# A change to a kernel

A Trainium2 kernel in raw Bass. Each change is traced through the code before it is run; then its result is given, and at the end why.

## The inputs

From the reference program:

~~~python
kernel_name = 'mk_xattn_ffn_d1_seqx_r4_3c2c3c'
~~~

The reference program's inputs, by name, type and shape:

~~~text
x: float32 [16, 256, 256]
ctx_1024: float32 [16, 256, 256]
L0_xattn_ifgate_w: float32 [16, 768]
L0_xattn_ifgate_b: float32 [16]
L0_xattn_outnorm_w: float32 [256]
L0_ffn_w1_w: float32 [1024, 256]
L0_ffn_w1_s: float32 [1024]
L0_ffn_w2_w: float32 [1024, 256]
L0_ffn_w2_s: float32 [1024]
L0_ffn_h1_w: float32 [1024, 1024]
L0_ffn_h1_s: float32 [1024]
L0_ffn_h2_w: float32 [1024, 1024]
L0_ffn_h2_s: float32 [1024]
L0_ffn_w3_w: float32 [256, 1024]
L0_ffn_w3_s: float32 [256]
~~~

## The kernel

This version passes the check below. Parts that the changes do not touch are left out, as marked.

~~~python
from contextlib import ExitStack
import numpy as np
import concourse.bass as bass
from concourse import mybir
ALU = mybir.AluOpType
ACT = mybir.ActivationFunctionType
AX = mybir.AxisListType
F32 = mybir.dt.float32
F32R = mybir.dt.float32r
BF16 = mybir.dt.bfloat16
I32 = mybir.dt.int32
P = 128
BATCH, SEQ, DIM = 16, 256, 256
HEADS, DH = 8, 32
HID = 1024
TILES = SEQ // P
CH = DIM // P
KH = HID // P
ROWGRP = P // DH
DV = DH + 1
CAP = 15.0
SCORE_SCALE = float(1.0 / np.sqrt(DH))
BACKEND_EPS, RMS_EPS, LN_EPS = 5e-05, 1e-06, 1e-05
MASKED = 1e30
RSQRT_SEED = 0x5F3759DF
W = 2
PAIRS = BATCH // W
NT = W * SEQ
Q = W * TILES
BH = W * HEADS
UNIT = 1024
# ... lines 32 to 36 left out
UNITS = UNIT_W3 + KH * DIM // UNIT
COLS = UNITS * UNIT
LOADS = ((0, 2), (0, 2), (1, 2), (1, 2), (1, 1), (1, 3), (2, 4), (2, 4), (3, 2))
LAYERS = 4
GELU = 4
STAGE = 4
RAW = 4
ROW_G, ROW_FLOOR, ROW_CHUNK = 0, 32, 64
ROWS = ROW_CHUNK + BH
GATE_COLS = ROW_FLOOR + BH
ROW_LOW = 64
SPLIT_COLS = ROW_LOW + GATE_COLS
SPLIT_WIDTH = SPLIT_COLS + HEADS
COMPARED_BEFORE_LAST = 6
RSQRT_STEPS = 11
NORM_STEPS = 3 + RSQRT_STEPS
MIX_STEPS = 8 + RSQRT_STEPS + 1
GATE_STEPS = 3
SCAN_STEPS = 6
RESIDUAL_STEPS = 3
MASK_STEPS = W * CH
EXP_STEPS = W * CH
SMAT_STEPS = W * ROWGRP
def build(nc, x, ctx_tok, ctx_t, gate_w, gate_b, outnorm_w, w_cols, scales, w3_s, out):
    with ExitStack() as stack:
        def sb(name, shape, dt=F32):
            return stack.enter_context(nc.sbuf_tensor(name, shape, dt))
        def sem(name):
            return stack.enter_context(nc.semaphore(name))
        x1_kept = nc.dram_tensor("x1_kept", [PAIRS, P, Q, DIM], F32, kind="Internal").ap()
        m_rows = nc.dram_tensor("m_rows", [BH, SEQ], F32, kind="Internal").ap()
# ... lines 68 to 79 left out
        xs = [sb(f"xs{n}", [P, Q, DIM]) for n in range(2)]
# ... lines 81 to 93 left out
        y_tmp = num[:, 0:Q * DIM].rearrange("p (b n) -> p b n", b=W)
        w3s_b = sb("w3s_b", [P, DIM])
# ... lines 96 to 112 left out
        ps_f = stack.enter_context(nc.psum_tensor("ps_f", [P, 4, NT], F32))
        ps_a = stack.enter_context(nc.psum_tensor("ps_a", [P, 4, NT], F32))
# ... lines 115 to 164 left out
        s_far = sem("s_far")
        s_near = sem("s_near")
        s_num = sem("s_num")
        s_mix = sem("s_mix")
        s_resid = sem("s_resid")
        s_x1kept = sem("s_x1kept")
        s_norm2 = sem("s_norm2")
        s_z2 = sem("s_z2")
        s_z2T = sem("s_z2T")
        s_z2hi = sem("s_z2hi")
        s_z2lo = sem("s_z2lo")
        s_ab = sem("s_ab")
        s_silu = sem("s_silu")
        s_hf = sem("s_hf")
        s_hi1 = sem("s_hi1")
        s_lo1 = sem("s_lo1")
        s_mm = sem("s_mm")
        s_gelu = sem("s_gelu")
        s_hi = sem("s_hi")
        s_lo = sem("s_lo")
        s_ymm = sem("s_ymm")
        s_ysc = sem("s_ysc")
        s_y = sem("s_y")
        s_out = sem("s_out")
        def first(j):
            return isinstance(j, int) and j == 0
        def early(j):
            return isinstance(j, int) and j == 1
        def zT(j):
            return work[:, 0:CH] if first(j) else zT_buf[:]
        def ctxT(j):
            return work[:, CH:2 * CH] if first(j) else ctxT_buf[:]
        def spare(j, n):
            return xs[1][:].rearrange("p q d -> p (q d)")[:, n * SEQ:(n + 1) * SEQ]
        def gate_low(j):
            return spare(j, 0)[0:GATE_COLS] if early(j) else decay[0:GATE_COLS, Q * DIM:Q * DIM + SEQ]
        def gate_sum(j):
            return spare(j, 1)[0:GATE_COLS] if early(j) else decay[0:GATE_COLS, Q * DIM + SEQ:Q * DIM + 2 * SEQ]
        def f_row(j):
            return spare(j, 2)[0:BH] if early(j) else state[0:BH, 0:SEQ]
        def m_row(j):
            return spare(j, 3)[0:BH] if early(j) else state[0:BH, SEQ:2 * SEQ]
        def gate_bank(j, n):
            return ps_f[:, n] if early(j) else ps_a[:, n]
        def resident(i):
            return xs[i % 2] if isinstance(i, int) else xs[0]
        def turn_of(i):
            return 2 * i % 4 if isinstance(i, int) else 0
        def reuse(eng, semaphore, value):
            if not (isinstance(value, int) and value <= 0):
                eng.wait_ge(semaphore, value)
        def score_tiles(b):
            return decay[:, b * HEADS * SEQ:(b + 1) * HEADS * SEQ].rearrange("p (c r n) -> p c r n", c=CH, r=ROWGRP)
        def decay_of(b, h, t):
            at = ((b * HEADS + h) * TILES + t) * P
            return decay[:, at:at + P]
        ORDER = [u for n in range(N_W1) for u in (UNIT_W1 + n, UNIT_W2 + n)] + list(range(UNIT_H1, UNITS))
        PER_SLOT = [len(range(n, UNITS, STAGE)) for n in range(STAGE)]
        def weights_in(eng, layer):
            eng.wait_ge(s_wgt[layer], 16 * sum(n == layer for n, _ in LOADS))
        def unit_landed(i, u):
            q = ORDER.index(u)
            return s_unit[q % STAGE], 16 * (PER_SLOT[q % STAGE] * i + q // STAGE + 1)
        def if_general(eng, path):
            eng.wait_ge(s_general, 1)
            with eng.If(eng.value_load(general[0:1, 0:1]) != 0):
                with eng.Fori(0, PAIRS) as i:
                    path(i)
        block = stack.enter_context(nc.Block())
        def raw(n):
            return decay[:, n % RAW * UNIT:(n % RAW + 1) * UNIT]
        def marks(n):
            return z[:].rearrange("p q d -> p (q d)")[:, n % 2 * UNIT // 2:(n % 2 + 1) * UNIT // 2].bitcast(BF16)
        @block.sync
        def _(sp):
            def load_z(j):
                reuse(sp, s_zT, j)
                sp.dma_start(z[:], x[j]).then_inc(s_zin, 16)
            def load_ctxT(j):
                reuse(sp, s_qk, W * j if j > 1 else 0)
                sp.dma_start(ctxT(j), ctx_t[j]).then_inc(s_ctxT[j % 2], 16)
            def load_v(j):
                reuse(sp, s_pv, Q * j)
                reuse(sp, s_kwt, j)
                sp.dma_start(v_aug[:], ctx_tok[j]).then_inc(s_v, 16)
            def load_x(j):
                if early(j):
                    sp.wait_ge(s_scan, SCAN_STEPS * 2)
                    sp.wait_ge(s_mst, 16 * 2)
                reuse(sp, s_out, 16 * (j - 1))
                sp.dma_start(xs[j % 2][:], x[j]).then_inc(s_xin[j % 2], 16)
            def keep_rows(j):
                sp.wait_ge(s_scan, SCAN_STEPS * j + 3)
                for b in range(W):
                    reuse(sp, s_mall[b], 16 * j)
                sp.dma_start(m_rows, m_row(j)).then_inc(s_mst, 16)
            def spread_max(j):
                sp.wait_ge(s_mst, 16 * j + 16)
                reuse(sp, s_pv, Q * j)
                if j:
                    sp.wait_ge(s_mix, MIX_STEPS * (j - 1) + 5)
                for b in range(W):
                    part = slice(b * HEADS, (b + 1) * HEADS)
                    sp.dma_start(decay[:, b * HEADS * SEQ:(b + 1) * HEADS * SEQ].rearrange("p (h t) -> p h t", h=HEADS),
                                 m_rows[part].rearrange("(o h) t -> o h t", o=1).to_broadcast([P, HEADS, SEQ]))\
                      .then_inc(s_mall[b], 16)
            def keep_x1(j):
                sp.wait_ge(s_resid, RESIDUAL_STEPS * (j + 1))
                sp.dma_start(x1_kept[j], xs[j % 2][:]).then_inc(s_x1kept, 16)
            def store(i):
                sp.wait_ge(s_y, W * (i + 1))
                sp.dma_start(out[i], xs[i % 2][:]).then_inc(s_out, 16)
            def load_raw(n):
                if n < RAW:
                    sp.wait_ge(s_mix, MIX_STEPS * PAIRS)
                else:
                    sp.wait_ge(s_inexact, n - RAW + 1)
                sp.dma_start(raw(n), w_cols[:, n * UNIT:(n + 1) * UNIT]).then_inc(s_raw[n % RAW], 16)
            load_z(0)
            sp.dma_start(gw_in, gate_w).then_inc(s_gw, 16)
            load_ctxT(0)
            sp.wait_ge(s_gb0, 1)
            sp.dma_start(gb_in[:], gate_b).then_inc(s_const, 16)
            load_z(1)
            load_ctxT(1)
            load_v(0)
            load_x(0)
            sp.dma_start(gain_b[:], outnorm_w.to_broadcast([P, DIM])).then_inc(s_gain, 16)
            sp.dma_start(scl[:], scales).then_inc(s_layer_const, 16)
            sp.dma_start(w3s_b[:], w3_s.to_broadcast([P, DIM])).then_inc(s_layer_const, 16)
            keep_rows(0)
            spread_max(0)
            keep_rows(1)
            spread_max(1)
            load_v(1)
            load_x(1)
            keep_x1(0)
            for i in range(PAIRS):
                j, g = i + 1, i + 2
                if j < PAIRS and j > 1:
                    load_x(j)
                if g < PAIRS:
                    load_z(g)
                    load_ctxT(g)
                    load_v(g)
                if j < PAIRS:
                    keep_x1(j)
                if g < PAIRS:
                    keep_rows(g)
                    spread_max(g)
                if i == PAIRS - 2:
                    for n in range(COMPARED_BEFORE_LAST + RAW):
                        load_raw(n)
                if i == PAIRS - 1:
                    for n in range(COMPARED_BEFORE_LAST + RAW, UNITS):
                        load_raw(n)
                store(i)
            sp.wait_ge(s_x1kept, 16 * PAIRS)
            sp.wait_ge(s_out, 16 * PAIRS)
            def general_path(i):
                g = PAIRS + i
                sp.wait_ge(s_out, 16 * g)
                sp.sem_inc(s_alone, 1)
                sp.dma_start(xs[0][:], x1_kept[bass.ds(i, 1)].rearrange("b p q d -> (b p) q d")).then_inc(s_x1in, 16)
                for q, u in enumerate(ORDER):
                    if q < STAGE:
                        sp.wait_ge(s_ymm, Q * g)
                    elif q < 2 * STAGE:
                        sp.wait_ge(s_ab, KH * g + (KH // 2 if q < STAGE + 2 else KH))
                    else:
                        sp.wait_ge(s_mm, 2 * KH * g + q - 2 * STAGE + 1)
                    sp.sem_inc(s_alone, 1)
                    sp.dma_start(stage[:, q % STAGE * UNIT:(q % STAGE + 1) * UNIT], w_cols[:, u * UNIT:(u + 1) * UNIT])\
                      .then_inc(s_unit[q % STAGE], 16)
                sp.wait_ge(s_y, W * g + W)
                sp.sem_inc(s_alone, 1)
                sp.dma_start(out[bass.ds(i, 1)].rearrange("b p q d -> (b p) q d"), xs[0][:]).then_inc(s_out, 16)
                sp.wait_ge(s_out, 16 * g + 16)
                sp.sem_inc(s_alone, 1)
            if_general(sp, general_path)
        @block.gpsimd
        def _(pool):
            pool.memset(gb_in[:], 0.0).then_inc(s_gb0, 1)
            def load_weights(loads):
                for n in loads:
                    layer, units = LOADS[n]
                    start = sum(u for _, u in LOADS[:n]) * UNIT
                    part = slice(start, start + units * UNIT)
                    pool.dma_start(wgt[:, part], w_cols[:, part]).then_inc(s_wgt[layer], 16)
            def weigh_keys(j):
                pool.wait_ge(s_ecols, j + 1)
                pool.wait_ge(s_v, 16 * j + 16)
                reuse(pool, s_z2T, j)
                for b in range(W):
                    w = e_cols[:, 0, 1, b * HEADS:(b + 1) * HEADS].rearrange("p (h o) -> p h o", o=1).to_broadcast([P, HEADS, DH])
                    last = pool.tensor_tensor(k_wt[:, b], v_aug[:, b * TILES, :, 0:DH], w, ALU.mult)
                last.then_inc(s_kwt, 1)
            def split_keys_low(j):
                pool.wait_ge(s_keys_hi, j + 1)
                pool.tensor_tensor(keys_lo, ctxT(j), keys_hi.bitcast(F32), ALU.subtract).then_inc(s_keys_lo, 1)
            def split_normed_low(j):
                pool.wait_ge(s_zhi, j + 1)
                pool.tensor_tensor(normed_lo, zT(j), normed_hi.bitcast(F32), ALU.subtract).then_inc(s_zlo, 1)
# ... lines 368 to 397 left out
            def general_path(i):
                pool.sem_inc(s_alone, 1)
            if_general(pool, general_path)
        @block.scalar
        def _(act):
            def split_keys(j):
                act.wait_ge(s_ctxT[j % 2], 16 * (j // 2) + 16)
                reuse(act, s_gate, j)
                if j >= 2:
                    act.wait_ge(s_mm, 2 * KH * (j - 2) + KH)
                act.activation(keys_hi, ctxT(j), ACT.Copy).then_inc(s_keys_hi, 1)
            def take_zT(j):
                act.wait_ge(s_zT, j + 1)
                source = ps_f[:, 0:CH] if early(j) else ps_a[:, 0:CH]
                act.activation(zT(j), source, ACT.Copy).then_inc(s_zTe, 1)
                reuse(act, s_gate, j)
                if j >= 2:
                    act.wait_ge(s_mm, 2 * KH * (j - 2) + KH)
                act.activation(normed_hi, source, ACT.Copy).then_inc(s_zhi, 1)
            def take_gate_low(j):
                act.wait_ge(s_gate, j + 1)
                act.activation(gate_low(j), gate_bank(j, 2)[ROW_LOW:SPLIT_COLS, 0:SEQ], ACT.Copy).then_inc(s_gate_low, 1)
            def soft_cap(j):
                act.wait_ge(s_gate_sum, j + 1)
                act.activation(rows[0:GATE_COLS], gate_sum(j), ACT.Tanh, bias=gb[:], scale=1.0 / CAP).then_inc(s_gact, 1)
            def softplus(j):
                act.preload_act_table_set("natural_log_exp_and_others")
                act.wait_ge(s_gact, GATE_STEPS * j + 1)
                if j >= 2:
                    act.wait_ge(s_num, j)
                act.activation(f_row(j), rows[ROW_FLOOR:GATE_COLS], ACT.Exp, scale=-CAP).then_inc(s_gact, 1)
                act.wait_ge(s_gact, GATE_STEPS * j + 2)
                act.activation(f_row(j), f_row(j), ACT.Ln, bias=1.0).then_inc(s_gact, 1)
            def take_cols(j):
                act.wait_ge(s_colT, j + 1)
                reuse(act, s_mask, MASK_STEPS * j)
                act.activation(cols[:].rearrange("p t r -> p (t r)"), gate_bank(j, 2)[:, SEQ:SEQ + TILES * ROWS], ACT.Copy)\
                   .then_inc(s_cols, 1)
            def decay_cols(j):
                act.wait_ge(s_cols, j + 1)
                reuse(act, s_num, j)
                for k, r0 in enumerate((ROW_FLOOR, ROW_CHUNK)):
                    last = act.activation(e_cols[:, :, k, :], cols[:, :, r0:r0 + BH], ACT.Exp)
                last.then_inc(s_ecols, 1)
            def decays(j):
                for n in range(EXP_STEPS):
                    act.wait_ge(s_mask, MASK_STEPS * j + n + 1)
                    part = decay[:, n * ROWGRP * SEQ:(n + 1) * ROWGRP * SEQ]
                    act.activation(part, part, ACT.Exp, scale=-1.0).then_inc(s_exp, 1)
            def take_near(j):
                act.wait_ge(s_pv, Q * j + W)
                dst = num[:].rearrange("p (b t e) -> p b t e", b=W, t=TILES)[:, :, 0]
                act.activation(dst, ps_a[:, 2:4, 0:HEADS * DV], ACT.Copy).then_inc(s_near, 1)
            def take_z2T(j):
                act.wait_ge(s_z2T, j + 1)
                act.activation(z2_hi, ps_a[:, 0:CH], ACT.Copy).then_inc(s_z2hi, 1)
            def silu(i, m):
                bank = (turn_of(i) + 2 * m) % 4
                act.wait_ge(s_ab, KH * i + m + 1)
                act.activation(work[:, m % 2], ps_f[:, bank], ACT.Silu, scale=scl[:, 0, m:m + 1]).then_inc(s_silu, 1)
            def hi_1(i, m):
                act.wait_ge(s_hf, KH * i + m + 1)
                act.activation(h_hi[0][:, m], work[:, 2 + m % 2], ACT.Copy).then_inc(s_hi1, 1)
            def gelu(i, layer, m):
# ... lines 462 to 465 left out
                else:
                    act.wait_ge(s_lo, n - GELU + 1)
                act.activation(work[:, m % GELU], ps_f[:, (turn_of(i) + m) % 4], ACT.Gelu,
                               scale=scl[:, 2 + layer, m:m + 1]).then_inc(s_gelu, 1)
# ... lines 470 to 522 left out
            def general_path(i):
                take_z2T(PAIRS + i)
                batch(PAIRS + i, False, False)
            if_general(act, general_path)
        @block.vector
        def _(dve):
            count = {}
            def link(chain, base, ins):
                count[chain] = count.get(chain, 0) + 1
                ins.then_inc(chain, 1)
                dve.wait_ge(chain, base + count[chain])
            def rsqrt(chain, base, tile, n):
                v, half, prod, y = (tile[:, k, 0:n] for k in range(4))
                link(chain, base, dve.tensor_scalar(half.bitcast(I32), v.bitcast(I32), 1, None, ALU.logical_shift_right))
                link(chain, base, dve.tensor_scalar(y.bitcast(I32), half.bitcast(I32), -1.0, float(RSQRT_SEED), ALU.mult, ALU.add))
                for _ in range(3):
                    link(chain, base, dve.tensor_tensor(prod, y, y, ALU.mult))
                    link(chain, base, dve.scalar_tensor_tensor(prod, prod, -0.5, v, ALU.mult, ALU.mult))
                    link(chain, base, dve.scalar_tensor_tensor(y, prod, 1.5, y, ALU.add, ALU.mult))
            def norm_stats(chain, j, src):
                base = NORM_STEPS * j
                count[chain] = 0
                for q in range(Q):
                    last = dve.bn_stats(stats[:, q], src[:, q])
                link(chain, base, last)
                if not isinstance(j, int):
                    dve.sem_inc(s_alone, 1)
                for q in range(Q):
                    last = dve.bn_aggr(mv[:, q], stats[:, q])
                link(chain, base, last)
                link(chain, base, dve.tensor_scalar(nw[:, 0, 0:Q], mv[:, :, 1], LN_EPS, None, ALU.add))
            def norm_rsqrt(chain, j):
                rsqrt(chain, NORM_STEPS * j, nw, Q)
                assert count[chain] == NORM_STEPS
            def norm_apply(j, src, dst, done):
                for q in range(Q):
                    last = dve.tensor_scalar(dst[:, q], src[:, q], mv[:, q, 0:1], nw[:, 3, q:q + 1], ALU.subtract, ALU.mult)
                last.then_inc(done, 1)
                dve.wait_ge(done, j + 1)
            def norm_1_stats(j):
                dve.wait_ge(s_zin, 16 * j + 16)
                norm_stats(s_norm1, j, z)
            def norm_1_apply(j):
                norm_apply(j, z, z, s_z)
            def norm_2_stats(j, src):
                norm_stats(s_norm2, j, src)
            def norm_2_apply(j, src):
                norm_apply(j, src, z2, s_z2)
            def split_gate_weights():
                dve.memset(gw_split[:].bitcast(F32), 0.0).then_inc(s_cleared, 1)
                dve.wait_ge(s_gw, 16)
                dve.tensor_copy(gw[:, 0:CH], gw_in[:, 0:CH])
                dve.tensor_tensor(gw[:, CH:2 * CH], gw_in[:, CH:2 * CH], gw_in[:, 2 * CH:3 * CH], ALU.add).then_inc(s_gw_split, 1)
                dve.wait_ge(s_gw_split, 1)
                dve.wait_ge(s_cleared, 2)
                for k, r0 in enumerate((ROW_G, ROW_FLOOR)):
                    at = slice(HEADS + r0, 2 * HEADS + r0)
                    dve.tensor_copy(gw_split[:, :, at], gw[:, :, k * HEADS:(k + 1) * HEADS]).then_inc(s_gw_split, 1)
                dve.wait_ge(s_gw_split, 3)
                for k, r0 in enumerate((ROW_G, ROW_FLOOR)):
# ... lines 583 to 586 left out
            def add_gate_low(j):
                dve.wait_ge(s_gate_low, j + 1)
                dve.tensor_tensor(gate_sum(j), gate_bank(j, 2)[0:GATE_COLS, 0:SEQ], gate_low(j), ALU.add).then_inc(s_gate_sum, 1)
            def scan_f(j):
                dve.wait_ge(s_gact, GATE_STEPS * j + GATE_STEPS)
                n = SCAN_STEPS * j
                f = f_row(j)
                dve.tensor_tensor_scan(f, f, f, 0.0, ALU.add, ALU.max).then_inc(s_scan, 1)
                dve.wait_ge(s_scan, n + 1)
                g = rows[ROW_G:ROW_G + BH]
                dve.scalar_tensor_tensor(g, g, CAP, f, ALU.mult, ALU.add).then_inc(s_scan, 1)
                dve.wait_ge(s_scan, n + 2)
            def scan_m(j):
                n = SCAN_STEPS * j
                f, m = f_row(j), m_row(j)
                g = rows[ROW_G:ROW_G + BH]
                reuse(dve, s_mst, 16 * j)
                dve.tensor_tensor_scan(m, g, g, -MASKED, ALU.max, ALU.max).then_inc(s_scan, 1)
                dve.wait_ge(s_scan, n + 3)
                c = m[:, P - 1:P]
                dve.tensor_tensor(rows[ROW_FLOOR:GATE_COLS], f, m, ALU.subtract).then_inc(s_scan, 1)
                dve.tensor_scalar(rows[ROW_CHUNK:ROWS, 0:P], g[:, 0:P], c, None, ALU.subtract).then_inc(s_scan, 1)
                dve.tensor_scalar(rows[ROW_CHUNK:ROWS, P:SEQ], m[:, P:SEQ], -1.0, c, ALU.mult, ALU.add).then_inc(s_scan, 1)
            def masks(j):
                dve.wait_ge(s_cols, j + 1)
                for b in range(W):
                    dve.wait_ge(s_mall[b], 16 * j + 16)
                    for c in range(CH):
                        for h in range(c * ROWGRP, (c + 1) * ROWGRP):
                            for t in range(TILES):
                                part = decay_of(b, h, t)
                                row = ROW_G + b * HEADS + h
                                last = dve.scalar_tensor_tensor(part, part, cols[:, t, row:row + 1], future[:],
                                                                ALU.subtract, ALU.add)
                        last.then_inc(s_mask, 1)
            def floors(j):
                dve.wait_ge(s_ecols, j + 1)
                e = e_cols[:, :, 0, :].rearrange("p t (b h) -> p b t h", b=W)
                for b in range(W):
                    last = dve.tensor_scalar(floor[:, b], e[:, b], BACKEND_EPS, None, ALU.add)
                last.then_inc(s_floor, 1)
            def weigh_scores(j, b):
                for r in range(ROWGRP):
                    dve.wait_ge(s_qk, W * j + b + 1)
                    dve.wait_ge(s_exp, EXP_STEPS * j + CH * (b + 1))
                    s = score_tiles(b)[:, :, r]
                    dve.scalar_tensor_tensor(s, ps_a[:, r].rearrange("p (c n) -> p c n", c=CH), SCORE_SCALE, s, ALU.mult, ALU.mult)\
                       .then_inc(s_smat, 1)
            def take_state(j):
                dve.wait_ge(s_st, j + 1)
                mask = head_mask[:].rearrange("p c h d -> p (c h d)").rearrange("p (o n) -> p o n", o=1)\
                    .to_broadcast([P, W, HEADS * DV])
                dve.tensor_tensor(state[:].rearrange("p (b n) -> p b n", b=W), ps_a[:, 0:W, 0:HEADS * DV], mask, ALU.mult)\
                   .then_inc(s_state, 1)
            def take_far(j):
                dve.wait_ge(s_farmm, j + 1)
                far = state[:].rearrange("p (b h d) -> p b h d", b=W, d=DV)
                u = e_cols[:, 1, 1, :].rearrange("p (b h o) -> p b h o", b=W, o=1).to_broadcast([P, W, HEADS, DV])
                dve.tensor_tensor(far, ps_a[:, 0:W, 0:HEADS * DV].rearrange("p b (h d) -> p b h d", d=DV), u, ALU.mult)\
                   .then_inc(s_far, 1)
            def take_num(j):
                dve.wait_ge(s_far, j + 1)
                dve.wait_ge(s_pv, Q * j + Q)
                dst = num[:].rearrange("p (b t e) -> p b t e", b=W, t=TILES)[:, :, 1]
                dve.tensor_tensor(dst, ps_a[:, 2:4, 0:HEADS * DV], state[:].rearrange("p (b n) -> p b n", b=W), ALU.add)\
                   .then_inc(s_num, 1)
            def mix_divide(j):
                count[s_mix] = 0
                base = MIX_STEPS * j
                total = heads[:, :, DH]
                dve.wait_ge(s_near, j + 1)
                dve.wait_ge(s_num, j + 1)
                dve.wait_ge(s_floor, j + 1)
                link(s_mix, base, dve.scalar_tensor_tensor(den[:, 0], total, -1.0, total, ALU.mult, ALU.max))
                link(s_mix, base, dve.scalar_tensor_tensor(den[:, 0], den[:, 0], BACKEND_EPS,
                                                           floor[:].rearrange("p b t h -> p (b t h)"), ALU.add, ALU.max))
                link(s_mix, base, dve.reciprocal(den[:, 1], den[:, 0]))
            def mix_square(j):
                base = MIX_STEPS * j
                sq = h_sq.rearrange("p (n d) -> p n d", d=DH)
                link(s_mix, base, dve.tensor_tensor(sq, heads[:, :, 0:DH], heads[:, :, 0:DH], ALU.mult))
                link(s_mix, base, dve.tensor_reduce(rms[:, 2], sq, AX.X, ALU.add))
                link(s_mix, base, dve.tensor_tensor(rms[:, 2], rms[:, 2], den[:, 1], ALU.mult))
                link(s_mix, base, dve.scalar_tensor_tensor(rms[:, 2], rms[:, 2], 1.0 / DH, den[:, 1], ALU.mult, ALU.mult))
                link(s_mix, base, dve.tensor_scalar(rms[:, 0], rms[:, 2], RMS_EPS, None, ALU.add))
            def mix_rsqrt(j):
                base = MIX_STEPS * j
                rsqrt(s_mix, base, rms, Q * HEADS)
                link(s_mix, base, dve.tensor_tensor(den[:, 0], rms[:, 3], den[:, 1], ALU.mult))
                assert count[s_mix] == MIX_STEPS
            def residual(j):
                n = RESIDUAL_STEPS * j
                h = heads[:, :, 0:DH]
                per_head = den[:, 0].rearrange("p (h o) -> p h o", o=1).to_broadcast([P, Q * HEADS, DH])
                dve.tensor_tensor(h, h, per_head, ALU.mult).then_inc(s_resid, 1)
                dve.wait_ge(s_resid, n + 1)
                if j == 0:
                    dve.wait_ge(s_gain, 17)
                split = h.rearrange("p (q h) d -> p q h d", q=Q)
                gain = gain_b[:].rearrange("p (o h d) -> p o h d", o=1, d=DH).to_broadcast([P, Q, HEADS, DH])
                dve.tensor_tensor(split, split, gain, ALU.mult).then_inc(s_resid, 1)
                dve.wait_ge(s_resid, n + 2)
                dve.wait_ge(s_xin[j % 2], 16 * (j // 2) + 16)
                kept = xs[j % 2][:].rearrange("p q (h d) -> p (q h) d", d=DH)
                dve.tensor_tensor(kept, h, kept, ALU.add).then_inc(s_resid, 1)
                dve.wait_ge(s_resid, n + 3)
            def take_z2T(j):
                dve.wait_ge(s_z2hi, j + 1)
                dve.tensor_tensor(z2_lo, ps_a[:, 0:CH], z2_hi.bitcast(F32), ALU.subtract).then_inc(s_z2lo, 1)
            def swiglu(i, m):
                n = KH * i + m
                bank = (turn_of(i) + 2 * m + 1) % 4
                dve.wait_ge(s_silu, n + 1)
                if m >= 2:
                    dve.wait_ge(s_lo1, n - 1)
                dve.scalar_tensor_tensor(work[:, 2 + m % 2], ps_f[:, bank], scl[:, 1, m:m + 1], work[:, m % 2],
                                         ALU.mult, ALU.mult).then_inc(s_hf, 1)
            def lo_1(i, m):
                dve.wait_ge(s_hi1, KH * i + m + 1)
                dve.tensor_tensor(h_lo[0][:, m], work[:, 2 + m % 2], h_hi[0][:, m].bitcast(F32), ALU.subtract).then_inc(s_lo1, 1)
            def lo(i, layer, m):
                dve.wait_ge(s_hi, 2 * KH * i + KH * layer + m + 1)
                dve.tensor_tensor(h_lo[1 - layer][:, m], work[:, m % GELU], h_hi[1 - layer][:, m].bitcast(F32),
                                  ALU.subtract).then_inc(s_lo, 1)
            def finish(i):
                kept = resident(i)[:].rearrange("p (b t) d -> p b (t d)", b=W)
                scale = w3s_b[:].rearrange("p (o d) -> p o d", o=1).to_broadcast([P, TILES, DIM])
                for b in range(W):
                    dve.wait_ge(s_ymm, Q * i + W * TILES - W + b + 1)
                    bank = (turn_of(i) + b) % 4
                    dve.tensor_tensor(y_tmp[:, b].rearrange("p (t d) -> p t d", t=TILES),
                                      ps_f[:, bank].rearrange("p (t d) -> p t d", t=TILES), scale, ALU.mult).then_inc(s_ysc, 1)
                if isinstance(i, int):
                    dve.wait_ge(s_x1kept, 16 * i + 16)
                for b in range(W):
                    dve.wait_ge(s_ysc, W * i + b + 1)
                    dve.tensor_tensor(kept[:, b], y_tmp[:, b], kept[:, b], ALU.add).then_inc(s_y, 1)
            def compare(n):
                if n == 0:
                    for layer in range(LAYERS):
                        weights_in(dve, layer)
                dve.wait_ge(s_raw[n % RAW], 16 * (n // RAW) + 16)
                if n >= 2:
                    dve.wait_ge(s_inexact, n - 1)
                dve.scalar_tensor_tensor(marks(n), raw(n), 1.0, wgt[:, n * UNIT:(n + 1) * UNIT].bitcast(F32),
                                         ALU.mult, ALU.not_equal, accum_out=inexact[:, n:n + 1]).then_inc(s_inexact, 1)
            def sum_inexact():
                dve.wait_ge(s_inexact, UNITS)
                dve.tensor_reduce(inexact_sum[:], inexact[:], AX.X, ALU.add).then_inc(s_inexact_sum, 1)
            def decide():
                dve.wait_ge(s_inexact_all, 1)
                dve.tensor_scalar(general[:], ps_a[0:1, 0, 0:1], 0.0, None, ALU.is_gt).then_inc(s_general, 1)
            def batch(i, a_stage, g_stage, last=False):
                j, g = i + 1, i + 2
                for m in range(KH):
                    swiglu(i, m)
                    if m >= 1:
                        lo_1(i, m - 1)
                lo_1(i, KH - 1)
                if a_stage:
                    masks(j)
                    floors(j)
# ... lines 749 to 767 left out
                if a_stage:
                    mix_square(j)
                    mix_rsqrt(j)
                    residual(j)
                    norm_2_stats(j, xs[j % 2])
                for m in range(KH):
                    lo(i, 1, m)
                    if a_stage and m == 1:
                        norm_rsqrt(s_norm2, j)
                        norm_2_apply(j, xs[j % 2])
                    if g_stage and m == 2:
                        add_gate_low(g)
                    if g_stage and m == 3:
                        scan_f(g)
                    if g_stage and m == 4:
                        scan_m(g)
                    if last:
                        compare(COMPARED_BEFORE_LAST + KH + m)
                    elif a_stage and not g_stage and m >= KH - COMPARED_BEFORE_LAST:
                        compare(m - KH + COMPARED_BEFORE_LAST)
                if last:
                    sum_inexact()
                if a_stage:
                    take_z2T(j)
                finish(i)
                if last:
                    decide()
            dve.memset(rows[:], 0.0).then_inc(s_cleared, 1)
            norm_1_stats(0)
            norm_rsqrt(s_norm1, 0)
            norm_1_apply(0)
            split_gate_weights()
            dve.wait_ge(s_const, 16)
            dve.tensor_scalar(gb[:], gb_in[:], 1.0 / CAP, None, ALU.mult).then_inc(s_gb, 1)
            add_gate_low(0)
            scan_f(0)
            scan_m(0)
            norm_1_stats(1)
            norm_rsqrt(s_norm1, 1)
            norm_1_apply(1)
            dve.wait_ge(s_gain, 16)
            dve.tensor_scalar(gain_b[:], gain_b[:], 1.0, None, ALU.add).then_inc(s_gain, 1)
            dve.wait_ge(s_ident, 8)
            masks(0)
            floors(0)
            weigh_scores(0, 0)
            add_gate_low(1)
            weigh_scores(0, 1)
            take_state(0)
            scan_f(1)
            scan_m(1)
            take_far(0)
# ... lines 820 to 823 left out
            residual(0)
            norm_2_stats(0, xs[0])
            norm_rsqrt(s_norm2, 0)
            norm_2_apply(0, xs[0])
            take_z2T(0)
            dve.wait_ge(s_layer_const, 32)
            for i in range(PAIRS):
                batch(i, i + 1 < PAIRS, i + 2 < PAIRS, last=i == PAIRS - 1)
            def general_path(i):
                g = PAIRS + i
                dve.wait_ge(s_x1in, 16 * i + 16)
                norm_2_stats(g, xs[0])
                norm_rsqrt(s_norm2, g)
                norm_2_apply(g, xs[0])
                take_z2T(g)
                batch(g, False, False)
            if_general(dve, general_path)
        @block.tensor
        def _(pe):
            def turn(src, to, done):
                for c in range(CH):
                    for q in range(Q):
                        last = pe.transpose(to[:, c, q * P:(q + 1) * P], src[:, q, c * P:(c + 1) * P], ident[:])
                last.then_inc(done, 1)
            def turn_z(j):
                pe.wait_ge(s_z, j + 1)
                if j >= 2:
                    pe.wait_ge(s_num, j)
                turn(z, ps_f[:, 0:CH] if early(j) else ps_a[:, 0:CH], s_zT)
            def turn_z2(j):
                pe.wait_ge(s_z2, j + 1)
                if isinstance(j, int) and j + 1 < PAIRS:
                    pe.wait_ge(s_zhi, j + 2)
                turn(z2, ps_a[:, 0:CH], s_z2T)
            def gates(j):
# ... lines 859 to 861 left out
                if j >= 2:
                    pe.wait_ge(s_num, j)
                to = gate_bank(j, 2)[0:SPLIT_COLS, 0:SEQ]
                for b in range(W):
                    at = slice(HEADS * (1 - b), HEADS * (1 - b) + SPLIT_COLS)
                    for c in range(CH):
                        for part in (keys_hi, keys_lo):
                            pe.matmul(to, gw_split[:, CH + c, at], part[:, c, b * SEQ:(b + 1) * SEQ],
                                      start=(b == 0 and c == 0 and part is keys_hi), stop=False)
                pe.wait_ge(s_zlo, j + 1)
                for b in range(W):
                    at = slice(HEADS * (1 - b), HEADS * (1 - b) + SPLIT_COLS)
                    for c in range(CH):
                        for part in (normed_hi, normed_lo):
                            last = pe.matmul(to, gw_split[:, c, at], part[:, c, b * SEQ:(b + 1) * SEQ], start=False,
                                             stop=(b == W - 1 and c == CH - 1 and part is normed_lo))
                last.then_inc(s_gate, 1)
            def turn_rows(j):
                pe.wait_ge(s_scan, SCAN_STEPS * j + SCAN_STEPS)
                for t in range(TILES):
                    at = SEQ + t * ROWS
                    last = pe.transpose(gate_bank(j, 2)[:, at:at + ROWS], rows[:, t * P:(t + 1) * P], ident[0:ROWS, 0:ROWS])
                last.then_inc(s_colT, 1)
            def scores(j, b):
# ... lines 886 to 890 left out
                else:
                    pe.wait_ge(s_smat, SMAT_STEPS * j + ROWGRP)
                for t in range(TILES):
                    for c in range(CH):
                        for r in range(ROWGRP):
                            d = slice(r * DH, (r + 1) * DH)
                            col = (c * TILES + t) * P
                            at = slice((b * TILES + t) * P, (b * TILES + t + 1) * P)
                            last = pe.matmul(ps_a[:, r, col:col + P], ctxT(j)[d, c, at], zT(j)[d, c, at], start=True, stop=True)
                last.then_inc(s_qk, 1)
            def make_state(j):
                pe.wait_ge(s_kwt, j + 1)
                pe.wait_ge(s_smat, SMAT_STEPS * j + SMAT_STEPS)
                for b in range(W):
                    for c in range(CH):
                        h = slice(c * ROWGRP, (c + 1) * ROWGRP)
                        last = pe.matmul(ps_a[:, b, c * ROWGRP * DV:(c + 1) * ROWGRP * DV], k_wt[:, b, h, :],
                                         v_aug[:, b * TILES, h, :], start=True, stop=True)
                last.then_inc(s_st, 1)
            def values(j, t, b):
                if t == 1:
                    pe.wait_ge(s_near, j + 1)
                for h in range(HEADS):
                    last = pe.matmul(ps_a[:, 2 + b, h * DV:(h + 1) * DV], decay_of(b, h, t), v_aug[:, b * TILES + t, h, :],
                                     start=True, stop=True)
                last.then_inc(s_pv, 1)
            def read_state(j):
                pe.wait_ge(s_state, j + 1)
                for b in range(W):
                    at = slice((b * TILES + 1) * P, (b * TILES + 2) * P)
                    for c in range(CH):
                        n = ROWGRP * DV
                        last = pe.matmul(ps_a[:, b, c * n:(c + 1) * n], zT(j)[:, c, at],
                                         state[:, (b * CH + c) * n:(b * CH + c + 1) * n], start=True, stop=True)
                last.then_inc(s_farmm, 1)
            def columns(u, col, width, as_is):
                if as_is:
                    slot = ORDER.index(u) % STAGE
                    return stage[:, slot * UNIT + col:slot * UNIT + col + width]
                return wgt[:, u * UNIT + col:u * UNIT + col + width]
            def moving(a, as_is):
                return a.bitcast(F32) if as_is else a
            def swiglu(i, m, as_is):
                bank = (turn_of(i) + 2 * m) % 4
                if m == 1:
                    reuse(pe, s_ysc, W * i)
                if m >= 2:
                    pe.wait_ge(s_hf, KH * i + m - 1)
                per = KH // N_W1
                for half, base in enumerate((UNIT_W1, UNIT_W2)):
                    if as_is and m % per == 0:
                        pe.wait_ge(*unit_landed(i - PAIRS, base + m // per))
                    for c in range(CH):
                        w = columns(base + m // per, (m % per * CH + c) * P, P, as_is)
                        pe.matmul(ps_f[:, bank + half], w, moving(z2_hi[:, c], as_is), start=(c == 0), stop=False)
                        last = pe.matmul(ps_f[:, bank + half], w, moving(z2_lo[:, c], as_is), start=False, stop=(c == CH - 1))
                last.then_inc(s_ab, 1)
            def hidden(i, layer, m, ks, as_is):
                group = KH * layer + m
                unit = UNIT_H1 + group
                bank = (turn_of(i) + m) % 4
                if ks[0] == 0:
                    if as_is:
                        pe.wait_ge(*unit_landed(i - PAIRS, unit))
                    if group < 4:
                        pe.wait_ge(s_hf, KH * i + 7 + group // 2)
                    else:
                        pe.wait_ge(s_gelu, 2 * KH * i + group - 3)
                for k in ks:
                    if m < 2:
                        if layer == 0:
                            pe.wait_ge(s_lo1, KH * i + k + 1)
                        else:
                            pe.wait_ge(s_lo, 2 * KH * i + k + 1)
                    w = columns(unit, k * P, P, as_is)
                    pe.matmul(ps_f[:, bank], w, moving(h_hi[layer][:, k], as_is), start=(k == 0), stop=False)
                    last = pe.matmul(ps_f[:, bank], w, moving(h_lo[layer][:, k], as_is), start=False, stop=(k == KH - 1))
                if ks[-1] == KH - 1:
                    last.then_inc(s_mm, 1)
            def hidden_layer(i, layer, as_is, between, within, after):
                for k in range(KH - 1):
                    for m in range(2):
                        hidden(i, layer, m, (k,), as_is)
                    between(k)
                for m in range(2):
                    hidden(i, layer, m, range(KH - 1, KH), as_is)
                    after(m)
                for m in range(2, KH):
                    hidden(i, layer, m, range(KH // 2), as_is)
                    within(m)
                    hidden(i, layer, m, range(KH // 2, KH), as_is)
                    after(m)
            def project(i, as_is):
                per = UNIT // DIM
                def part(b, t, ks):
                    bank = (turn_of(i) + b) % 4
                    q = b * TILES + t
                    for k in ks:
                        if as_is and k % per == 0:
                            pe.wait_ge(*unit_landed(i - PAIRS, UNIT_W3 + k // per))
                        pe.wait_ge(s_lo, 2 * KH * i + KH + max(k + 1, 5 + b))
                        w = columns(UNIT_W3 + k // per, k % per * DIM, DIM, as_is)
                        to = ps_f[:, bank, t * DIM:(t + 1) * DIM]
                        pe.matmul(to, moving(h_hi[0][:, k, q * P:(q + 1) * P], as_is), w, start=(k == 0), stop=False)
                        last = pe.matmul(to, moving(h_lo[0][:, k, q * P:(q + 1) * P], as_is), w, start=False, stop=(k == KH - 1))
                    return last
                for b in range(W):
                    part(b, 0, range(KH - 1))
                for b in range(W):
                    part(b, 0, range(KH - 1, KH)).then_inc(s_ymm, 1)
                for b in range(W):
                    part(b, 1, range(KH)).then_inc(s_ymm, 1)
            def count_inexact():
                pe.wait_ge(s_inexact_sum, 1)
                pe.matmul(ps_a[0:1, 0, 0:1], inexact_sum[:], ones[:], start=True, stop=True).then_inc(s_inexact_all, 1)
            def batch(i, a_stage, g_stage, as_is=False, last=False):
                j, g = i + 1, i + 2
                if as_is:
                    pe.wait_ge(s_y, W * i)
                weights_in(pe, 0)
                pe.wait_ge(s_z2lo, i + 1)
                for m in range(KH):
                    swiglu(i, m, as_is)
                    if a_stage and m == 4:
                        scores(j, 0)
                def after_2(m):
                    if a_stage and m == 3:
                        scores(j, 1)
                    if a_stage and m == 5:
                        make_state(j)
                        values(j, 0, 0)
                    if a_stage and m == 6:
                        read_state(j)
                def after_3(m):
                    if g_stage and m == 2:
                        gates(g)
                    if a_stage and m == 6:
                        turn_z2(j)
                    if g_stage and m == 7:
                        turn_rows(g)
                def within_2(m):
                    if a_stage and m == 6:
                        values(j, 0, 1)
                    if a_stage and m == 7:
                        values(j, 1, 0)
                def between_2(k):
                    pass
                def between_3(k):
                    if a_stage and k == 0:
                        values(j, 1, 1)
                    if g_stage and k == 3:
                        turn_z(g)
                def within_3(m):
                    pass
                weights_in(pe, 1)
                hidden_layer(i, 0, as_is, between_2, within_2, after_2)
                weights_in(pe, 2)
                hidden_layer(i, 1, as_is, between_3, within_3, after_3)
                weights_in(pe, 3)
                project(i, as_is)
                if last:
                    count_inexact()
            def keep_clock(products):
                for _ in range(products):
                    pe.matmul(ps_f[:, 3, 0:P], ident[:], ident[:], start=True, stop=True)
            pe.wait_ge(s_ident, 5)
            keep_clock(12)
            turn_z(0)
            gates(0)
            keep_clock(12)
            pe.wait_ge(s_cleared, 1)
            turn_rows(0)
            turn_z(1)
            scores(0, 0)
            gates(1)
            scores(0, 1)
            make_state(0)
            for b in range(W):
                values(0, 0, b)
            read_state(0)
            for b in range(W):
                values(0, 1, b)
            turn_rows(1)
            keep_clock(24)
# ... lines 1075 to 1078 left out
            def general_path(i):
                turn_z2(PAIRS + i)
                batch(PAIRS + i, False, False, as_is=True)
            if_general(pe, general_path)
def kernel(x, ctx_1024, L0_xattn_ifgate_w, L0_xattn_ifgate_b, L0_xattn_outnorm_w, L0_ffn_w1_w, L0_ffn_w1_s, L0_ffn_w2_w,
# ... lines 1084 to 1086 left out
    def tok(a):
        return np.ascontiguousarray(np.asarray(a).reshape(PAIRS, Q, P, DIM).transpose(0, 2, 1, 3))
    ctx = np.asarray(ctx_1024)
    v_aug = np.ones((PAIRS, P, Q, HEADS, DV), np.float32)
    v_aug[..., 0:DH] = tok(ctx).reshape(PAIRS, P, Q, HEADS, DH)
    ctx_t = np.ascontiguousarray(ctx.reshape(PAIRS, NT, CH, P).transpose(0, 3, 2, 1))
    def up(w):
        return np.asarray(w).reshape(N_W1, KH // N_W1, P, CH, P).transpose(0, 4, 1, 3, 2).reshape(N_W1, P, UNIT)
    def square(w):
        return np.asarray(w).reshape(KH, P, KH, P).transpose(0, 3, 2, 1).reshape(KH, P, UNIT)
    def down(w):
        n = KH * DIM // UNIT
        return np.asarray(w).reshape(DIM, n, KH // n, P).transpose(1, 3, 2, 0).reshape(n, P, UNIT)
    w_units = np.concatenate([up(L0_ffn_w1_w), up(L0_ffn_w2_w), square(L0_ffn_h1_w), square(L0_ffn_h2_w),
                              down(L0_ffn_w3_w)])
# ... lines 1102 to 1109 left out
    arrays = {
        "x": tok(x), "ctx_tok": v_aug, "ctx_t": ctx_t, "gate_w": gate_w, "gate_b": gate_b,
        "outnorm_w": np.ascontiguousarray(np.asarray(L0_xattn_outnorm_w).reshape(1, DIM)),
        "w_cols": w_cols, "scales": scales, "w3_s": np.ascontiguousarray(np.asarray(L0_ffn_w3_s).reshape(1, DIM)),
    }
    nc = bacc.Bacc("TRN2", target_bir_lowering=False, num_devices=1, dynamic_dma_scratch_size=8192)
    args = {n: nc.dram_tensor(n, a.shape, F32, kind="ExternalInput").ap() for n, a in arrays.items()}
    out = nc.dram_tensor("out", (PAIRS, P, Q, DIM), F32, kind="ExternalOutput").ap()
    build(nc, out=out, **args)
    got = run_bass_kernel_spmd(nc, [arrays], core_ids=[0]).results[0]["out"]
    return np.ascontiguousarray(np.asarray(got).transpose(0, 2, 1, 3).reshape(BATCH, SEQ, DIM))
~~~

## The check

Each version is built for the chip and then run in the instruction-level simulator with its race detector on. The run must end, and the outputs must be finite and agree with the reference within bounds. A version can fail by a data race, a semaphore race, a deadlock, NaN or inf, wrong values, a read of memory that it has not written, or a refusal by the build. The simulator fills memory that was never written with NaN and refuses most reads of bytes that still belong to an earlier tile.

## Change 1, to the kernel above

~~~diff
--- before.py
+++ after.py
@@ -186,6 +186,9 @@
         s_ysc = sem("s_ysc")
         s_y = sem("s_y")
         s_out = sem("s_out")
+        s_tail_scaled = sem("s_tail_scaled")
+        s_tail_y = sem("s_tail_y")
+        s_tail_out = [sem(f"s_tail_out{n}") for n in range(Q - 1)]
         def first(j):
             return isinstance(j, int) and j == 0
         def early(j):
@@ -274,6 +277,14 @@
             def store(i):
                 sp.wait_ge(s_y, W * (i + 1))
                 sp.dma_start(out[i], xs[i % 2][:]).then_inc(s_out, 16)
+            def store_last(i):
+                for q in range(Q):
+                    b, t = q // TILES, q % TILES
+                    if t:
+                        sp.wait_ge(s_y, W * i + b + 1)
+                    else:
+                        sp.wait_ge(s_tail_y, b + 1)
+                    sp.dma_start(out[i][:, q], xs[i % 2][:, q]).then_inc(s_out if q == Q - 1 else s_tail_out[q], 16)
             def load_raw(n):
                 if n < RAW:
                     sp.wait_ge(s_mix, MIX_STEPS * PAIRS)
@@ -318,7 +329,11 @@
                 if i == PAIRS - 1:
                     for n in range(COMPARED_BEFORE_LAST + RAW, UNITS):
                         load_raw(n)
-                store(i)
+                    store_last(i)
+                else:
+                    store(i)
+            for n in range(Q - 1):
+                sp.wait_ge(s_tail_out[n], 16)
             sp.wait_ge(s_x1kept, 16 * PAIRS)
             sp.wait_ge(s_out, 16 * PAIRS)
             def general_path(i):
@@ -721,6 +736,21 @@
                 for b in range(W):
                     dve.wait_ge(s_ysc, W * i + b + 1)
                     dve.tensor_tensor(kept[:, b], y_tmp[:, b], kept[:, b], ALU.add).then_inc(s_y, 1)
+            def finish_last(i):
+                for q in range(Q):
+                    b, t = q // TILES, q % TILES
+                    at, bank = slice(t * DIM, (t + 1) * DIM), (turn_of(i) + q) % 4
+                    dve.wait_ge(s_ymm, Q * i + q + 1)
+                    scaled = dve.tensor_tensor(y_tmp[:, b, at], ps_f[:, bank, 0:DIM], w3s_b[:], ALU.mult)
+                    if t:
+                        scaled.then_inc(s_ysc, 1)
+                        dve.wait_ge(s_ysc, W * i + b + 1)
+                    else:
+                        scaled.then_inc(s_tail_scaled, 1)
+                        dve.wait_ge(s_tail_scaled, b + 1)
+                        dve.wait_ge(s_x1kept, 16 * i + 16)
+                    kept = resident(i)[:, q]
+                    dve.tensor_tensor(kept, y_tmp[:, b, at], kept, ALU.add).then_inc(s_y if t else s_tail_y, 1)
             def compare(n):
                 if n == 0:
                     for layer in range(LAYERS):
@@ -789,9 +819,11 @@
                     sum_inexact()
                 if a_stage:
                     take_z2T(j)
-                finish(i)
                 if last:
+                    finish_last(i)
                     decide()
+                else:
+                    finish(i)
             dve.memset(rows[:], 0.0).then_inc(s_cleared, 1)
             norm_1_stats(0)
             norm_rsqrt(s_norm1, 0)
@@ -980,20 +1012,29 @@
                     within(m)
                     hidden(i, layer, m, range(KH // 2, KH), as_is)
                     after(m)
-            def project(i, as_is):
+            def project(i, as_is, final):
                 per = UNIT // DIM
                 def part(b, t, ks):
-                    bank = (turn_of(i) + b) % 4
                     q = b * TILES + t
+                    n = q if final else b
+                    bank, col = (turn_of(i) + n) % 4, 0 if final else t * DIM
                     for k in ks:
                         if as_is and k % per == 0:
                             pe.wait_ge(*unit_landed(i - PAIRS, UNIT_W3 + k // per))
-                        pe.wait_ge(s_lo, 2 * KH * i + KH + max(k + 1, 5 + b))
+                        pe.wait_ge(s_lo, 2 * KH * i + KH + max(k + 1, 5 + n))
                         w = columns(UNIT_W3 + k // per, k % per * DIM, DIM, as_is)
-                        to = ps_f[:, bank, t * DIM:(t + 1) * DIM]
+                        to = ps_f[:, bank, col:col + DIM]
                         pe.matmul(to, moving(h_hi[0][:, k, q * P:(q + 1) * P], as_is), w, start=(k == 0), stop=False)
                         last = pe.matmul(to, moving(h_lo[0][:, k, q * P:(q + 1) * P], as_is), w, start=False, stop=(k == KH - 1))
                     return last
+                if final:
+                    for t in range(TILES):
+                        part(0, t, range(KH - 1))
+                    for t in range(TILES):
+                        part(0, t, range(KH - 1, KH)).then_inc(s_ymm, 1)
+                    for t in range(TILES):
+                        part(1, t, range(KH)).then_inc(s_ymm, 1)
+                    return
                 for b in range(W):
                     part(b, 0, range(KH - 1))
                 for b in range(W):
@@ -1047,7 +1088,7 @@
                 weights_in(pe, 2)
                 hidden_layer(i, 1, as_is, between_3, within_3, after_3)
                 weights_in(pe, 3)
-                project(i, as_is)
+                project(i, as_is, last)
                 if last:
                     count_inexact()
             def keep_clock(products):
~~~

### Trace

1. Hunks in order.
 - Semaphores: adds `s_tail_scaled`, `s_tail_y` and three `s_tail_out` (Q = W*TILES = 4, so Q-1 = 3).
 - sync: `store_last` sends four DMAs, one per `q`, from `xs[i % 2][:, q]`; the last increments `s_out`.
 - sync loop: `store_last` at i = PAIRS-1 = 7, followed by waits on the three tail semaphores.
 - vector: `finish_last` uses one PSUM bank per `q` and increments `s_ysc`, `s_y`, `s_tail_scaled`, `s_tail_y`.
 - vector `batch`: the last batch calls `finish_last`, then `decide`.
 - tensor: `project` gains `final`; four banks of `ps_f`, columns 0:256, wait `max(k+1, 5+n)`.
 - tensor `batch`: passes `last`.

2. Totals after batch 7. Old `finish` gave `s_ysc` +2 and `s_y` +2; `finish_last` gives `s_ysc` +1 at q=1 and q=3, `s_y` likewise. At i=7: `s_ysc` goes 14 to 16, `s_y` 14 to 16. `s_ymm` gets 2 + 2 = 4 = Q, to 32. `s_out` gets one 16, to 128 = 16*PAIRS. The general path at g=8 waits `s_out` 128, `s_ymm` Q*8 = 32, `s_ysc` W*8 = 16, `s_y` 16. All match.

3. PE order in `project` final: (0,0) k 0..6, (0,1) k 0..6, (0,0) k 7 inc, (0,1) k 7 inc, (1,0) inc, (1,1) inc. So `s_ymm` runs 29, 30, 31, 32 for q = 0, 1, 2, 3. `finish_last` waits Q*7+q+1 = 29, 30, 31, 32. The TensorE page states matmuls complete in program order, so each value means the corresponding q. Banks: turn_of(7) = 14 % 4 = 2; q=0..3 map to banks 2, 3, 0, 1. `project` uses n = q with the same formula, column 0:DIM. `finish_last` reads `ps_f[:, bank, 0:DIM]`. They agree.

4. Are the accumulation groups safe? Groups (0,0) and (0,1) are open together but in banks 2 and 3. The PSUM page of the Trainium skill says a starting matmul clears the written bits of only its own bank. A bank holds 512 fp32, NT = 512, so each index of `ps_f` is one bank. No group is broken.

5. Do the banks still hold gelu inputs? Layer 1 hidden group m uses bank (2+m)%4: m=4 bank 2, m=5 bank 3, m=6 bank 0, m=7 bank 1. Project n takes bank (2+n)%4, last held by m = 4+n, read by gelu on ScalarE. The wait is `s_lo >= 2*KH*7 + KH + max(k+1, 5+n)`. For n=0, 5 means lo of m=0..4 is done; n=1 gives 6, m=5; n=2 gives 7, m=6; n=3 gives 8, m=7. `lo` for m waits `s_hi` of m, and the act side of `s_hi` is left out in part; `lo` reads `work[:, m % GELU]`, which gelu m wrote, so the chain gelu, hi, lo orders the bank read, as it already did for n=0,1. For q=1, k=0 waits 6, which requires lo m=5, whose matmul precedes in PE order. No circular wait: all layer-1 hidden matmuls are issued before `project`.

6. Does `h_hi[0]`/`h_lo[0]` exist for k? `lo(i,1,m)` writes `h_lo[0][:, m]`; wait is at least k+1. For (0,0) k=7 the wait is 8. It holds for every part.

7. Can the vector engine deadlock? In batch 7 the `lo(7,1,m)` loop, with `compare` calls, comes before `finish_last`, and `sum_inexact` before it. `compare(COMPARED_BEFORE_LAST+KH+m)` waits `s_raw`, loaded by sync `load_raw` calls that precede `store_last`, and those wait `s_inexact`, never a store. UNITS is W1+W2+16+2 units with N_W1 = 2 by `up` (KH*CH*P/UNIT = 2), so 22; 6+8+7 = 21 is last. Consistent. `count_inexact` waits `s_inexact_sum`, emitted before `finish_last`; `decide` still comes after.

8. `count_inexact` writes `ps_a` bank 0, whereas `finish_last` reads `ps_f`; these are separate tensors. At i=7, a_stage is False, so no other `ps_a` user of a next pair appears. This closes.

9. `y_tmp` indexing: `y_tmp` is [P, 2, 512]; `y_tmp[:, b, at]` is [P, 256], `ps_f[:, bank, 0:DIM]` is [P, 256], `w3s_b[:]` [P, 256]. One PSUM input and one SBUF input: legal under the PSUM page's single-PSUM-input limit. `kept = resident(7)[:, q]` is `xs[1][:, q]`, [P, 256]. The in-place add reads and writes the same element positions. `resident(7)` and `xs[i % 2]` agree: both `xs[1]`. `y_tmp` aliases `num`, among whose previous readers were `finish(6)` and batch 7's attention in batch 6: `residual(7)` waits `s_resid` n+3 after reading heads, whose layout is omitted. But `finish(6)` runs after that and writes the same bytes; its add reads of `y_tmp` in batch 6, are they ordered with the write at q=0? Between them lie `swiglu`, `lo_1`, `lo` with many waits, but is the completion of the adds known? The q=0 write waits `s_ymm` 29, which PE reaches through `s_lo`, raised by vector instructions after those adds. Old `finish(7)` had the identical ordering: write after read on one engine, through `s_lo` and `s_ymm`.

10. RAW inside `finish_last`. q=0: multiply increments `s_tail_scaled` to 1, wait 1, then add. q=1: `s_ysc` to 15, wait W*7+0+1 = 15. q=2: `s_tail_scaled` 2, wait b+1 = 2. q=3: `s_ysc` 16, wait 16. Each waits on its own producer. The regions of y_tmp and xs are disjoint per q.

11. Does the add overwrite `xs[1]` before `keep_x1(7)` has read it? q=0 waits `s_x1kept` 16*7+16 = 128, which covers all eight keeps. q=1 and q=3 follow on the same engine past that wait. Intermediate values of `s_x1kept` do not matter, since 128 is the full total. `keep_x1(7)` is issued at i=6 on sync, before `store_last`, so it cannot be blocked.

12. Stores. q=0 waits `s_tail_y` 1; q=1 waits `s_y` 15; q=2 `s_tail_y` 2; q=3 `s_y` 16. Each increments with its own add. Could `s_y` 15 come from another source? `s_y` stood at 14 after `finish(6)`, same engine. DMA slices `out[i][:, q]` and `xs[1][:, q]` are [P, DIM], 128 partitions, disjoint in DRAM. 1 KiB runs on both sides.

13. DMA completion semaphores. The DMA page of the Trainium skill warns that two DMAs in flight sharing a semaphore can meet a wait early. The three pieces have one semaphore each, waited at 16. The fourth shares `s_out` with `store(6)` (value 112). Is an `s_out` wait with both in flight ambiguous? The waits are `s_out` at 16*PAIRS = 128, the sum of everything; only all completions reach it. `load_x(j)` with `reuse(s_out, 16*(j-1))` ends at j=7, wait 96, issued at i=6 before store(6). Store(6) was also in flight beside store(7) in the old code, with the same total.

14. General path: `store` of g waits `s_out` 128, then 144; each follows the previous. `xs[0]` is reloaded only after `s_out` 128 at `if_general` entry. `project(i, as_is, last)` there has last False, so the old layout is kept; `finish` too. Its first `swiglu` has `reuse(s_ysc, 16)` at m==1, but writes banks 0,1 at m=0: these hold q=2,3 of pair 7. The as_is branch waits `s_y` W*8 = 16, the q=3 add, which comes after every PSUM read. This closes.

15. Weighing: no fault found. The riskiest access is q=2 and q=3 taking banks 0 and 1 while gelu may still read them; `max(k + 1, 5 + n)` orders it. Semaphore growth is five, with the total partly omitted. The forecast is a pass.

Verdict before the run: it passes the check (chance of passing: 92 in 100).

### Result

The version passed the check. It also gave the right result on a Trainium2 chip.

## Why change 1 passed

A near version failed with a data race:

~~~text
PsumBankConflict: PSUM bank conflict (core 0): DVE READ(ps_f) and the earlier PE WRITE(ps_f) both use PSUM bank 2, partitions 0-31, and nothing orders them: the earlier instruction is PE instruction #3944 and engine DVE is only synchronized with PE instructions through #3928.
Prior Instruction I-9404 :  PE Matmult out=[dt.float32@ps_f_set+1280:[[2048, 128], [1, 256]]] in=[dt.float32r@wgt_set+22272:[[22528, 128], [1, 256]], dt.float32r@h_lo0_set+3712:[[4096, 128], [1, 128]]] start_tensor_calc=False stop_tensor_calc=True tile_size=(128, 128) tile_position=(0, 0)  update:S[s_ymm]++1
[cut]
~~~

From that version to this one:

~~~diff
--- before.py
+++ after.py
@@ -740,7 +740,7 @@
                 for q in range(Q):
                     b, t = q // TILES, q % TILES
-                    at, bank = slice(t * DIM, (t + 1) * DIM), (turn_of(i) + b) % 4
+                    at, bank = slice(t * DIM, (t + 1) * DIM), (turn_of(i) + q) % 4
                     dve.wait_ge(s_ymm, Q * i + q + 1)
-                    scaled = dve.tensor_tensor(y_tmp[:, b, at], ps_f[:, bank, at], w3s_b[:], ALU.mult)
+                    scaled = dve.tensor_tensor(y_tmp[:, b, at], ps_f[:, bank, 0:DIM], w3s_b[:], ALU.mult)
                     if t:
                         scaled.then_inc(s_ysc, 1)
@@ -1013,22 +1013,26 @@
                     hidden(i, layer, m, range(KH // 2, KH), as_is)
                     after(m)
-            def project(i, as_is, last):
+            def project(i, as_is, final):
                 per = UNIT // DIM
                 def part(b, t, ks):
-                    bank = (turn_of(i) + b) % 4
                     q = b * TILES + t
+                    n = q if final else b
+                    bank, col = (turn_of(i) + n) % 4, 0 if final else t * DIM
                     for k in ks:
                         if as_is and k % per == 0:
                             pe.wait_ge(*unit_landed(i - PAIRS, UNIT_W3 + k // per))
-                        pe.wait_ge(s_lo, 2 * KH * i + KH + max(k + 1, 5 + b))
+                        pe.wait_ge(s_lo, 2 * KH * i + KH + max(k + 1, 5 + n))
                         w = columns(UNIT_W3 + k // per, k % per * DIM, DIM, as_is)
-                        to = ps_f[:, bank, t * DIM:(t + 1) * DIM]
+                        to = ps_f[:, bank, col:col + DIM]
                         pe.matmul(to, moving(h_hi[0][:, k, q * P:(q + 1) * P], as_is), w, start=(k == 0), stop=False)
                         last = pe.matmul(to, moving(h_lo[0][:, k, q * P:(q + 1) * P], as_is), w, start=False, stop=(k == KH - 1))
                     return last
-                if last:
-                    for b in range(W):
-                        for t in range(TILES):
-                            part(b, t, range(KH)).then_inc(s_ymm, 1)
+                if final:
+                    for t in range(TILES):
+                        part(0, t, range(KH - 1))
+                    for t in range(TILES):
+                        part(0, t, range(KH - 1, KH)).then_inc(s_ymm, 1)
+                    for t in range(TILES):
+                        part(1, t, range(KH)).then_inc(s_ymm, 1)
                     return
                 for b in range(W):
~~~

The easiest break is VectorE reading one finished slice from `ps_f` while TensorE still writes the next. The near version ran `part(b, t, range(KH))` with both t in bank `(turn_of(i) + b) % 4`. Pair 7 gives `turn_of` = 2, so q=0 and q=1 shared bank 2, at columns 0:256 and 256:512.

Its message names a DVE READ of bank 2 against PE #3944. That output offset is 1280 = 2*512 + 256, and `h_lo0_set+3712` = 7*512 + 128, so #3944 is the k=7 low product of q=1. DVE is ordered only through #3928. The 16 instructions #3929 to #3944 match q=1's 8*2 products, so the reader is likely q=0's multiply, released at `s_ymm` 29.

The passing version uses `n = q if final else b` with `(turn_of(i) + n) % 4`, and the same `+ q` in `finish_last`. Slices q=0..3 take banks 2, 3, 0, 1, so an early read shares no bank with later products. `max(k + 1, 5 + n)` holds each bank's first product until the `lo` of the layer group that last used it.

The rule, that a TensorE write and a VectorE read may not share a bank and quadrant even at other columns, is on the PSUM page and agrees with the message. Old `finish` read bank 2 only at `s_ymm` 31, after q=1's products.

The trace in hindsight. Step 3 decided it: q=0..3 take banks 2, 3, 0, 1 on both engines, with waits 29 to 32. It never posed the hazard of VectorE reading a bank while TensorE writes its other columns, which is what the near version shows; step 15 ranked gelu's bank reuse first instead.

Step 9's "Old `finish(7)` had the identical ordering" holds for what it names, the write after read of `y_tmp` on one engine, but not for the wait value: the old first multiply waited `s_ymm` 28 + 4 - 2 + 0 + 1 = 31, the new one 29.

Step 5 rested on the partly printed gelu and `s_hi` code, step 9 on an omitted heads layout, and step 15 on an incomplete semaphore total. The clean build and run settle the semaphore total for this build. The simulator pass supports the bank ordering, and the chip run gave the right result.

To carry over. When a final stage is split so VectorE evacuates one slice while TensorE computes the next, check that the slices lie in different PSUM banks, not just different columns, and that each new bank's previous reader is waited for.
